# Key projection, attention-times-values and gate-logit matmuls issued as four 32-column tiles of the TensorE array

A Trainium2 kernel in raw Bass, reviewed for correctness before it was run.

## The reference

~~~python
import numpy as np
import jax
import jax.numpy as jnp
def _softmax(x, axis=-1):
    return jax.nn.softmax(x, axis=axis)
def _gelu(x):
    return jax.nn.gelu(x, approximate=True)
def _silu(x):
    return jax.nn.silu(x)
def _sigmoid(x):
    return jax.nn.sigmoid(x)
def _layernorm(x, axis=-1, eps=1e-05):
    m = jnp.mean(x, axis=axis, keepdims=True)
    v = jnp.var(x, axis=axis, keepdims=True)
    return (x - m) / jnp.sqrt(v + eps)
def _scatter_add(tgt, idx, src, axis=0):
    return tgt.at[idx].add(src)
def _segment_sum(src, seg, n):
    return jax.ops.segment_sum(src, seg, n)
kernel_name = 'mk_flamingo_gated_d1_seqx_r4_84b567'
def setup_inputs(seed: int=0):
    np.random.seed(seed)
    _w = jnp.asarray
    def _rec_inputs():
        import jax
        import jax.numpy as jnp
        _rk = jax.random.key(seed)
        x = 7.22e-05 + 1 * jax.random.normal(jax.random.fold_in(_rk, 1), (32, 256, 256), jnp.float32)
        _lenS = 256 - jax.random.randint(jax.random.fold_in(_rk, 7), (32,), 0, max(1, 256 // 4) + 1, jnp.int32)
        _lenS2 = 77 - jax.random.randint(jax.random.fold_in(_rk, 8), (32,), 0, max(1, 77 // 4) + 1, jnp.int32)
        _ctx_1024P = jax.random.normal(jax.random.fold_in(_rk, 11), (32, 16, 256), jnp.float32)
        _ctx_1024c = jax.random.dirichlet(jax.random.fold_in(_rk, 511), 0.3 * jnp.ones((16,), jnp.float32), (32, 77))
        _ctx_1024t = jnp.einsum('bsk,bkd->bsd', _ctx_1024c, _ctx_1024P)
        _ctx_1024t = _ctx_1024t * jax.lax.rsqrt(jnp.mean(jnp.square(_ctx_1024t)) + 1e-12) * 0.953939
        ctx_1024 = 4.13588e-05 + 0.999923 * (_ctx_1024t + 0.3 * jax.random.normal(jax.random.fold_in(_rk, 611), (32, 77, 256), jnp.float32))
        _validS = jnp.arange(256)[None, :] < _lenS[:, None]
        _validS2 = jnp.arange(77)[None, :] < _lenS2[:, None]
        _causal = jnp.tril(jnp.ones((256, 256), dtype=bool))
        mask_BxS2_ik0 = jnp.where(jnp.broadcast_to(_validS2[:, :], (32, 77)), 0, 1).astype(jnp.int32)
        _g = jax.random.normal(jax.random.fold_in(_rk, 9001), (2, 1), jnp.float32)
        _g = jnp.sign(_g) * jnp.maximum(jnp.abs(_g), 1.0) + (_g == 0) * 1.0
        g_xattn = _g[0]
        g_ffn = _g[1]
        return (x, ctx_1024, mask_BxS2_ik0, g_xattn, g_ffn)
    x, ctx_1024, mask_BxS2_ik0, g_xattn, g_ffn = _rec_inputs()
    def _L0_xattn_setup():
        import jax, jax.numpy as jnp
        import numpy as np
        HID_DIM = 256
        N_HEADS = 16
        HEAD_DIM = HID_DIM // N_HEADS
        def _split_heads(x, B):
            return x.reshape(B, -1, N_HEADS, HEAD_DIM).transpose(0, 2, 1, 3)
        key = jax.random.key(seed)
        ks = jax.random.split(key, 12)
        B, S, D = (4, 512, HID_DIM)
        sc = 1.0 / np.sqrt(D)
        inp = {'query': jax.random.normal(ks[0], (B, S, D), jnp.float32), 'key': jax.random.normal(ks[1], (B, S, D), jnp.float32), 'value': jax.random.normal(ks[2], (B, S, D), jnp.float32), 'mask': jax.random.randint(ks[3], (B, S), 0, 2, jnp.int32), 'Wq': jax.random.normal(ks[4], (D, D), jnp.float32) * sc, 'bq': jnp.zeros((D,), jnp.float32), 'Wk': jax.random.normal(ks[5], (D, D), jnp.float32) * sc, 'bk': jnp.zeros((D,), jnp.float32), 'Wv': jax.random.normal(ks[6], (D, D), jnp.float32) * sc, 'bv': jnp.zeros((D,), jnp.float32), 'Wfc': jax.random.normal(ks[7], (D, D), jnp.float32) * sc, 'bfc': jnp.zeros((D,), jnp.float32)}
        return inp
    _L0_xattn_all = _L0_xattn_setup()
    _L0_xattn_in = {k: v for k, v in _L0_xattn_all.items() if k in ('Wq', 'bq', 'Wk', 'bk', 'Wv', 'bv', 'Wfc', 'bfc')}
    del _L0_xattn_all
    def _L0_ffn_setup():
        import jax, jax.numpy as jnp
        import numpy as np
        NUM_EXPERTS = 8
        TOP_K = 2
        key = jax.random.key(seed)
        ks = jax.random.split(key, 5)
        B, L, E, H, N = (2, 512, 256, 512, NUM_EXPERTS)
        return {'x': jax.random.normal(ks[0], (B, L, E), dtype=jnp.float32), 'gate_kernel': jax.random.normal(ks[1], (E, N), dtype=jnp.float32) / np.sqrt(E), 'w0_kernel': jax.random.normal(ks[2], (N, E, H), dtype=jnp.float32) / np.sqrt(E), 'w1_kernel': jax.random.normal(ks[3], (N, E, H), dtype=jnp.float32) / np.sqrt(E), 'wo_kernel': jax.random.normal(ks[4], (N, H, E), dtype=jnp.float32) / np.sqrt(H)}
    _L0_ffn_all = _L0_ffn_setup()
    _L0_ffn_in = {k: v for k, v in _L0_ffn_all.items() if k in ('gate_kernel', 'w0_kernel', 'w1_kernel', 'wo_kernel')}
    del _L0_ffn_all
    return {'x': x, 'ctx_1024': ctx_1024, 'mask_BxS2_ik0': mask_BxS2_ik0, 'g_xattn': g_xattn, 'g_ffn': g_ffn, 'L0_xattn_Wq': _L0_xattn_in['Wq'], 'L0_xattn_bq': _L0_xattn_in['bq'], 'L0_xattn_Wk': _L0_xattn_in['Wk'], 'L0_xattn_bk': _L0_xattn_in['bk'], 'L0_xattn_Wv': _L0_xattn_in['Wv'], 'L0_xattn_bv': _L0_xattn_in['bv'], 'L0_xattn_Wfc': _L0_xattn_in['Wfc'], 'L0_xattn_bfc': _L0_xattn_in['bfc'], 'L0_ffn_gate_kernel': _L0_ffn_in['gate_kernel'], 'L0_ffn_w0_kernel': _L0_ffn_in['w0_kernel'], 'L0_ffn_w1_kernel': _L0_ffn_in['w1_kernel'], 'L0_ffn_wo_kernel': _L0_ffn_in['wo_kernel']}
def reference(x, ctx_1024, mask_BxS2_ik0, g_xattn, g_ffn, L0_xattn_Wq, L0_xattn_bq, L0_xattn_Wk, L0_xattn_bk, L0_xattn_Wv, L0_xattn_bv, L0_xattn_Wfc, L0_xattn_bfc, L0_ffn_gate_kernel, L0_ffn_w0_kernel, L0_ffn_w1_kernel, L0_ffn_wo_kernel):
    import jax
    import jax.numpy as jnp
    def _L0_xattn_ref(query, key, value, mask, Wq, bq, Wk, bk, Wv, bv, Wfc, bfc):
        import jax, jax.numpy as jnp
        import numpy as np
        HID_DIM = 256
        N_HEADS = 16
        HEAD_DIM = HID_DIM // N_HEADS
        def _split_heads(x, B):
            return x.reshape(B, -1, N_HEADS, HEAD_DIM).transpose(0, 2, 1, 3)
        B = query.shape[0]
        Q = _split_heads(query @ Wq.T + bq, B)
        K = _split_heads(key @ Wk.T + bk, B)
        V = _split_heads(value @ Wv.T + bv, B)
        scale = jnp.sqrt(jnp.float32(HEAD_DIM))
        energy = jnp.einsum('bhqd,bhkd->bhqk', Q, K) / scale
        energy = jnp.where(mask[:, None, None, :] == 0, jnp.float32(-10000000000.0), energy)
        attention = jax.nn.softmax(energy, axis=-1)
        x = jnp.einsum('bhqk,bhkd->bhqd', attention, V)
        x = x.transpose(0, 2, 1, 3).reshape(B, -1, HID_DIM)
        return x @ Wfc.T + bfc
    def _L0_ffn_ref(x, gate_kernel, w0_kernel, w1_kernel, wo_kernel):
        import jax, jax.numpy as jnp
        import numpy as np
        NUM_EXPERTS = 8
        TOP_K = 2
        B, L, E = x.shape
        gate_logits = jnp.einsum('ble,en->bln', x, gate_kernel)
        top_k_weights, top_k_indices = jax.lax.top_k(gate_logits, TOP_K)
        softmax_probs = jax.nn.softmax(top_k_weights.astype(jnp.float32), axis=-1)
        weights = jnp.zeros_like(gate_logits)
        b_idx = jnp.arange(B)[:, None, None]
        l_idx = jnp.arange(L)[:, None]
        weights = weights.at[b_idx, l_idx, top_k_indices].set(softmax_probs)
        layer_w0 = jnp.einsum('ble,neh->blnh', x, w0_kernel)
        layer_w1 = jnp.einsum('ble,neh->blnh', x, w1_kernel)
        layer_mult = jax.nn.silu(layer_w0) * layer_w1
        intermediate = jnp.einsum('blnh,nhe->blne', layer_mult, wo_kernel)
        output = jnp.einsum('blne,bln->ble', intermediate, weights)
        return output
    x = x + jnp.tanh(g_xattn[0]) * _L0_xattn_ref(_layernorm(x, axis=-1), ctx_1024, ctx_1024, mask_BxS2_ik0, L0_xattn_Wq, L0_xattn_bq, L0_xattn_Wk, L0_xattn_bk, L0_xattn_Wv, L0_xattn_bv, L0_xattn_Wfc, L0_xattn_bfc)
    x = x + jnp.tanh(g_ffn[0]) * _L0_ffn_ref(_layernorm(x, axis=-1), L0_ffn_gate_kernel, L0_ffn_w0_kernel, L0_ffn_w1_kernel, L0_ffn_wo_kernel)
    return x
_drawn_inputs = setup_inputs
def setup_inputs(seed=0):
    import zlib
    import numpy as np
    out = dict(_drawn_inputs(seed))
    spreads = {'L0_xattn_bq': (0.0, 0.1),
     'L0_xattn_bk': (0.0, 0.1),
     'L0_xattn_bv': (0.0, 0.1),
     'L0_xattn_bfc': (0.0, 0.1)}
    factors = {}
    for name, (base, spread) in spreads.items():
        noise = np.random.default_rng([zlib.crc32(name.encode()), seed]).standard_normal(out[name].shape)
        drawn = base * np.exp(spread * noise) if base else spread * noise
        out[name] = jnp.asarray(drawn.astype(out[name].dtype))
    for name, factor in factors.items():
        out[name] = (out[name] * factor).astype(out[name].dtype)
    return out
~~~

## The kernel before

This version passed the check below.

Parts that the change does not touch are left out, as marked.

~~~python
from contextlib import ExitStack
import concourse.bass as bass
from concourse import mybir
F32 = mybir.dt.float32
BF16 = mybir.dt.bfloat16
F32R = mybir.dt.float32r
I32 = mybir.dt.int32
U32 = mybir.dt.uint32
U16 = mybir.dt.uint16
ALU = mybir.AluOpType
ACT = mybir.ActivationFunctionType
AX_X = mybir.AxisListType.X
P = 128
EPS = 1e-5
MASKED = -1e10
TOP_K = 2
ROW = 2
def flamingo_gated_layer(nc, x, ctx_in, mask, g_xattn, g_ffn, Wq, bq, Wk, bk, Wv, bv, Wfc, bfc,
                         gate_kernel, w0, w1, wo, out):
    B, S, D = x.shape
    K2 = ctx_in.shape[1]
    HD = 16
    H = D // HD
    QT = S // P
    NT = B * QT
    DC = D // P
    E, _, F = w0.shape
    FC = F // P
    scale = float(HD) ** -0.5
    assert QT == 2 and DC == 2 and B % 4 == 0
    HC = P // HD
    ROWS = 32
    HP = ROWS // HD
    RG = P // ROWS
    HB = HP * DC
    S_BANKS = [(n, h, HB) for n, h in enumerate(range(0, H, HB))]
    PAIR = HP * K2
    assert len(S_BANKS) == RG == 4 and HB * K2 <= 512
    HK = H * K2
    CH = -(-HK // P)
    first_head = [min(P * c // K2, H - 3) for c in range(CH)]
    VW = HD + 1
    T_GROUPS = [(0, 4), (4, 8), (8, CH)]
    REGION = NT + 1
    MOE_T = NT * TOP_K + E - 1
    SPARE = MOE_T - NT * TOP_K
    RW = D + ROW
    routed = nc.dram_tensor("routed_rows", [(E * REGION + SPARE) * P, RW], F32, kind="Internal").ap()
# ... lines 49 to 51 left out
    NQ = E * DC
    SLOTS = E - 1
    RING = SLOTS * DC
    HALF_UP = NT
    T1 = 20
    T2 = MOE_T - 2
    QW = 2 * F + FC // DC * D
    FR = QW // F
    assert FR == 3 and FC // DC * D == F and NQ == B // 2
    EARLY = 2 * DC
    split_w = nc.dram_tensor("split_weights", [NQ, P, 2 * QW], F32, kind="Internal").ap()
    with ExitStack() as ctx, ExitStack() as attention:
        memory = ctx
        def sb(name, shape, dt=F32):
            return memory.enter_context(nc.sbuf_tensor(name, shape, dt))
        def ps(name, shape, dt=F32):
            return ctx.enter_context(nc.psum_tensor(name, shape, dt))
        def sem(name):
            return ctx.enter_context(nc.semaphore(name))
# ... lines 71 to 92 left out
        W_NAMES = ("wk", "wq", "wv", "wfc")
        wT = {n: sb(f"{n}T", [P, DC, D]) for n in W_NAMES}
        gate_sb = sb("gate_sb", [P, DC, E])
        bias = sb("bias", [P, 3, DC])
        bfc_rows = sb("bfc_rows", [P, D])
# ... lines 98 to 107 left out
        pick_key = sb("pick_key", [K2, 3 * K2], BF16)
        head_i = sb("head_i", [P, CH, H], I32)
        head_f = sb("head_f", [P, CH, H])
        head_lt = sb("head_lt", [P, CH, H])
        head_of = sb("head_of", [P, CH, 3])
        token_id = sb("token_id", [P, NT])
        token_i = sb("token_i", [P, NT], I32)
# ... lines 115 to 125 left out
        xnT = sb("xnT", [P, DC, S])
        ctxT = sb("ctxT", [P, DC, K2])
        vparts = sb("vparts", [K2, 3, D], BF16)
        vrest = sb("vrest", [K2, D])
# ... lines 130 to 135 left out
        mrow = sb("mrow", [P, 2, K2], BF16)
        vbd = sb("vbd", [P, 2, CH, 3, VW])
        prob = sb("prob", [P, 2, CH * P])
        probT = sb("probT", [P, CH, P])
        mx = sb("mx", [P, 2, H])
        rden = sb("rden", [P, H])
# ... lines 142 to 156 left out
        rows = sb("rows", [P, 4, TOP_K, RW])
        xn2T = sb("xn2T", [P, DC, P])
        gated = sb("gated", [P, 3 * E])
        logit, ranks = gated[:, 0:E], gated[:, E:3 * E]
# ... lines 161 to 198 left out
        psA = ps("psA", [P, 512])
        psB = ps("psB", [P, 512])
        psK = psB[:, H * VW:H * VW + DC * K2]
        psLR, psL, psR = psT[:, D:D + 3 * E], psT[:, D:D + E], psT[:, D + E:D + 3 * E]
        psY = psG[:, D:2 * D]
        assert H * VW + DC * K2 <= 512 and E == 8
        raw_in, const_in, bfc_in, gates_in = [sem(f"raw_in{n}") for n in range(4)], sem("const_in"), sem("bfc_in"), sem("gates_in")
        mask_in, staged, wq_sb = [sem("mask_in0"), sem("mask_in1")], sem("staged"), sem("wq_sb")
# ... lines 207 to 238 left out
        CONST_LOADS = 3 * DC
        FIRST = 2 * K2
        N_IOTA = 9
        UNR = 2
        LOOPS = B // UNR
        PEELED = 2
# ... lines 245 to 252 left out
        TURN = 8
        LAG = 3
        LOADED = 3 * TURN
# ... lines 256 to 315 left out
        by_quarter = nc.dram_tensor("biases_by_quarter", [2, DC, P], F32, kind="Internal").ap()
        block = ctx.enter_context(nc.Block())
        @block.sync
        def _(sp):
# ... lines 320 to 327 left out
            sp.dma_start(mask_sb[:, FIRST:B * K2], mask_row[:, FIRST:B * K2].to_broadcast([P, B * K2 - FIRST])).then_inc(mask_in[1], 16)
            sp.dma_start(gate_sb[:], gate_kernel.rearrange("(c p) e -> p c e", p=P)).then_inc(gate_in, 16)
            sp.wait_ge(dv_const, 1)
            sp.dma_start(out[NT * P:NT * P + P, :], pad_rows[:, 0:D]).then_inc(pad_out, 16)
# ... lines 332 to 400 left out
        def _(gp):
            gp.memset(ident[:], 0.0).then_inc(iota_done, 1)
            gp.wait_ge(iota_done, 1)
            gp.affine_select(out=ident[:], in_=ident[:], compare_op=ALU.not_equal, fill=1.0, base=0,
                             pattern=[[-1, P]], channel_multiplier=1).then_inc(ident_done, 1)
            gp.iota(head_i[:], [[P, CH], [-K2, H]], base=0, channel_multiplier=1).then_inc(iota_done, 1)
            gp.iota(own_i[:], [[-HD, HC]], base=0, channel_multiplier=1).then_inc(iota_done, 1)
            gp.iota(token_i[:], [[P, NT]], base=0, channel_multiplier=1).then_inc(iota_done, 1)
# ... lines 409 to 426 left out
            def mask_keys(b, u):
                after(gp, *([(s_ps, RG * QT * (b - 1))] if known(b, 2) else []))
                gp.tensor_copy(mrow[:, u], masked[:, bass.ds(b * K2, K2)]).then_inc(mrow_done, 1)
            def residual(b, u, n):
# ... lines 431 to 549 left out
        def _(act):
            for n, v in enumerate((bq, bk)):
                act.dma_start(by_quarter[n].rearrange("c (j q) -> c j q", j=RG), v.rearrange("(j c q) -> c j q", c=DC, q=ROWS)).then_inc(staged, 16)
            act.dma_start(mask_sb[:, 0:FIRST], mask_row[:, 0:FIRST].to_broadcast([P, FIRST])).then_inc(mask_in[0], 16)
            act.dma_start(gates[:, 0:1], gx.to_broadcast([P, 1])).then_inc(gates_in, 16)
# ... lines 555 to 563 left out
            def w_evac(n, bank):
                act.wait_ge(wT_ps[n], 1)
                act.copy(wT[W_NAMES[n]][:].rearrange("p c d -> p (c d)"), bank).then_inc(wT_sb, 1)
            def ctx_evac(b):
                act.wait_ge(ctxT_ps, b + 1)
                if known(b, 1):
                    act.wait_ge(v_nat, b)
                act.copy(ctxT[:].rearrange("p c k -> p (c k)"), psK[:, 0:DC * K2]).then_inc(ctxT_sb, 1)
            def norm_1(b, u):
                act.wait_ge(rstd1, b + 1)
# ... lines 574 to 584 left out
            def t_evac(i, g):
                c0, c1 = T_GROUPS[g]
                act.wait_ge(t_ps, 3 * i + g + 1)
                if known(i, 1) and g == 0:
                    act.wait_ge(o_ps, i)
                act.copy(probT[:, c0:c1].rearrange("p c q -> p (c q)"), psT[:, 0:(c1 - c0) * P]).then_inc(t_sb, 1)
            def exp_scores(i, t):
                act.wait_ge(s_sub, i + 1)
# ... lines 593 to 598 left out
            def n2_evac(i):
                act.wait_ge(n2T_ps, i + 1)
                act.copy(xn2T[:].rearrange("p c q -> p (c q)"), psG[:, 0:D]).then_inc(n2T_sb, 1)
            def gated_evac(i):
                if i is not NT:
# ... lines 604 to 628 left out
            def spread_keys(b, u):
                act.wait_ge(k_sb, b + 1)
                if known(b, 2):
                    act.wait_ge(s_ps, RG * QT * (b - 1))
                for s in range(HP):
                    act.activation(kbd[:, u, :, :, s].rearrange("p a c k -> p (a c) k"), kT2[:].bitcast(F32).rearrange("p a c k -> p (a c) k"), ACT.Copy,
# ... lines 635 to 649 left out
            for c in range(DC):
                m = act.copy(wT["wk"][:, c].rearrange("p (c j q) -> p j c q", c=DC, j=RG),
                             banks4[:, 0, c * D:(c + 1) * D].rearrange("p (j c q) -> p j c q", c=DC, j=RG))
            m.then_inc(wT_sb, 1)
            x_evac(0)
# ... lines 655 to 762 left out
            def y_evac(t, u, q):
                act.wait_ge(ey_ps, t + 1)
                if known(t, 4):
                    act.wait_ge(added[u % 2], 16 * (q * (TURN // 2) + u // 2 - 1))
                act.activation(ey[:, u % 4], psB[:, D:2 * D], ACT.Copy, scale=ewt[:, u % 8:u % 8 + 1]).then_inc(ey_low, 1)
            last_q = range((E - 1) * DC, NQ)
            def fetch_last_up():
# ... lines 770 to 807 left out
        def _(dve):
# ... lines 809 to 812 left out
            dve.memset(ones[:], 1.0).then_inc(valid_done, 1)
            dve.memset(share[:], 1.0 / ROWS).then_inc(valid_done, 1)
            dve.memset(one_e[:], 1.0).then_inc(valid_done, 1)
            def stats_1(b, u, n, part):
# ... lines 817 to 840 left out
            dve.tensor_scalar(base[:], expert_f[:, 0], float(REGION * P), None, ALU.mult).then_inc(valid_done, 1)
            dve.memset(prob[:, :, HK:CH * P], 0.0).then_inc(valid_done, 1)
            dve.wait_ge(valid_done, 17)
            dve.scalar_tensor_tensor(out=own[:], in0=own_f[:], scalar=-0.5, in1=own_lt[:], op0=ALU.is_gt, op1=ALU.mult).then_inc(valid_done, 1)
# ... lines 845 to 851 left out
            dve.tensor_reduce(own2[:], own[:].rearrange("p (j s) -> p s j", s=HP), AX_X, ALU.add).then_inc(valid_done, 1)
            for c in range(CH):
                dve.tensor_copy(head_of[:, c], head_f[:, c, first_head[c]:first_head[c] + 3]).then_inc(valid_done, 1)
            dve.wait_ge(valid_done, 23 + CH)
            for u in range(2):
                dve.tensor_copy(vbd[:, u, :, :, HD], head_of[:]).then_inc(valid_done, 1)
            dve.wait_ge(valid_done, 25 + CH)
            dve.engine_nop().then_inc(dv_const, 1)
            dve.wait_ge(wT_ps[1], 1)
            for c in range(DC):
                m = dve.tensor_copy(wT["wq"][:, c].rearrange("p (c j q) -> p j c q", c=DC, j=RG),
                                    banks4[:, 1, c * D:(c + 1) * D].rearrange("p (j c q) -> p j c q", c=DC, j=RG))
                m.then_inc(wq_sb, 1)
            dve.wait_ge(const_in, 16 * CONST_LOADS)
            def late_constants():
# ... lines 867 to 871 left out
                dve.tensor_scalar(bfc_rows[:], bfc_rows[:], tanhg[:, 0:1], None, ALU.mult).then_inc(valid_done, 1)
                dve.wait_ge(valid_done, 28 + CH)
                dve.engine_nop().then_inc(dv_const, 1)
            def biased_low(dst, ps_part, bias_part, high):
# ... lines 876 to 880 left out
            def k_evac(b):
# ... lines 882 to 884 left out
                for a in range(DC):
                    dve.scalar_tensor_tensor(out=kT[:, a], in0=psK[:, a * K2:(a + 1) * K2], scalar=bias[:, 1, a:a + 1],
                                             in1=valid[:, bass.ds(b * K2, K2)], op0=ALU.add, op1=ALU.mult).then_inc(k_raw, 1)
            def k_low(b):
# ... lines 889 to 897 left out
            def v_evac(b, u):
                dve.wait_ge(v_ps, b + 1)
                dve.tensor_tensor(vbd[:, u, :, :, 0:HD].rearrange("p c h d -> p (c h) d"),
                                  psA[:, 0:CH * 3 * HD].rearrange("p (n d) -> p n d", d=HD),
                                  head_of[:].rearrange("p c (h o) -> p (c h) o", o=1).to_broadcast([P, CH * 3, HD]), ALU.mult).then_inc(v_sb, 1)
            S_ALL = psS[:, 0:RG, 0:HB * K2].rearrange("p n (h k) -> p n h k", k=K2)
            def s_largest(i, t):
                dve.wait_ge(s_ps, RG * (i + 1))
                dve.tensor_reduce(mx[:, t].rearrange("p (n h) -> p n h", n=RG), S_ALL, AX_X, ALU.max).then_inc(s_max, 1)
            def s_shift(i, t):
                dve.wait_ge(s_max, i + 1)
                dve.tensor_tensor(prob[:, t, 0:HK].rearrange("p (n h k) -> p n h k", n=RG, k=K2), S_ALL,
                                  mx[:, t].rearrange("p (n h o) -> p n h o", n=RG, o=1).to_broadcast([P, RG, HB, K2]),
                                  ALU.subtract).then_inc(s_sub, 1)
            def o_norm(i, part):
                ov = psB[:, 0:H * VW].rearrange("p (h d) -> p h d", d=VW)
                if part == 0:
                    dve.wait_ge(o_ps, i + 1)
# ... lines 916 to 1069 left out
                    v_evac(b + 1, 1 - u)
                if known(i + 1, 1):
                    stats_2(i, 0, 0)
            batches(dve, batch)
            def route(i):
                choose(i, i % QT, 0)
                choose(i, i % QT, 1)
                free_rows(i - 1, 0)
                choose(i, i % QT, 2)
                free_rows(i - 1, 1)
                choose(i, i % QT, 3)
                place(i - 1, (i - 1) % 4, 0)
                choose(i, i % QT, 4)
                place(i - 1, (i - 1) % 4, 1)
                choose(i, i % QT, 5)
                place(i - 1, (i - 1) % 4, 2)
            stats_2(NT - 2, 0, 1)
            residual_1(NT - 1, 1, 1, B - 1)
            for part in range(2):
                stats_2(NT - 1, 1, part)
            for i in range(NT - 3, NT):
                route(i)
            for part in range(2):
                free_rows(NT - 1, part)
            for part in range(3):
                place(NT - 1, 3, part)
            dve.wait_ge(base_done, NT)
            steps = [0]
            def step(m):
                m.then_inc(tab, 1)
                steps[0] += 1
                dve.wait_ge(tab, steps[0])
            step(dve.tensor_copy(base_i[:], base[:]))
            step(dve.tensor_tensor(cnt_f[:], base[:], region0[:], ALU.subtract))
            step(dve.tensor_scalar(cnt_f[:], cnt_f[:], float(P - 1), None, ALU.add))
            step(dve.tensor_copy(cnt_i[:], cnt_f[:]))
            step(dve.tensor_scalar(nt_i[:], cnt_i[:], P.bit_length() - 1, None, ALU.logical_shift_right))
            step(dve.tensor_copy(nt_f[:], nt_i[:]))
            step(dve.tensor_tensor_scan(tend[:], one_e[:], nt_f[:], 0.0, ALU.mult, ALU.add))
            step(dve.tensor_scalar(skip[:], nt_f[:], -1.0, float(REGION), ALU.mult, ALU.add))
            step(dve.tensor_tensor(past[:], tile_f[:].rearrange("p (t o) -> p t o", o=1).to_broadcast([P, MOE_T, E]),
                                   tend[:].rearrange("p (o e) -> p o e", o=1).to_broadcast([P, MOE_T, E]), ALU.is_ge))
            step(dve.tensor_reduce(texp[:], past[:], AX_X, ALU.add))
            step(dve.tensor_scalar(texp2[:], texp[:], float(E - 1), None, ALU.min))
            step(dve.tensor_scalar(tup_i[:], texp2[:], float(2 * 16 * DC), float(2 * 16 * DC), ALU.mult, ALU.add))
            step(dve.scalar_tensor_tensor(out=tslot_i[:], in0=texp2[:], scalar=SLOTS - 0.5, in1=texp2[:], op0=ALU.is_lt, op1=ALU.mult))
            step(dve.tensor_tensor(past[:], past[:], skip[:].rearrange("p (o e) -> p o e", o=1).to_broadcast([P, MOE_T, E]), ALU.mult))
            step(dve.tensor_reduce(tblk[:], past[:], AX_X, ALU.add))
            step(dve.tensor_tensor(tblk[:], tblk[:], tile_f[:], ALU.add))
            step(dve.tensor_copy(tblk_i[:], tblk[:]))
            dve.engine_nop().then_inc(tab_done, 1)
            step(dve.tensor_scalar(tneed[:], texp2[:], SLOTS - 0.5, float(2 * 16 * DC), ALU.is_ge, ALU.mult))
            step(dve.tensor_tensor(tdown_i[:], tneed[:], tup_i[:], ALU.add))
            step(dve.tensor_scalar(tneed[:], texp[:], E - 0.5, None, ALU.is_ge))
            step(dve.tensor_tensor(texp2[:, 1:MOE_T], texp[:, 1:MOE_T], texp[:, 0:MOE_T - 1], ALU.not_equal))
            step(dve.tensor_tensor(tneed[:, 1:MOE_T], tneed[:, 1:MOE_T], texp2[:, 1:MOE_T], ALU.max))
            step(dve.tensor_tensor(tneed[:, 1:MOE_T], tneed[:, 1:MOE_T], pair_f[:, 0:MOE_T - 1], ALU.add))
            step(dve.tensor_scalar(tadd_i[:, 0:MOE_T - 1], tneed[:, 1:MOE_T], 16.0, None, ALU.mult))
            dve.engine_nop().then_inc(tab_done, 1)
            def glu(t, u):
                dve.wait_ge(h1_ps, t + 1)
                dve.wait_ge(hs_done, t + 1)
                dve.tensor_tensor(hs[:], banks4[:, 2 + u % 2], hs[:], ALU.mult).then_inc(hg_done, 1)
            def low(t, u, src):
                dve.wait_ge(hgT_hi, t + 1)
                dve.tensor_tensor(hgT[:, u % 2, 1].rearrange("p c q -> p (c q)"), src, hgT[:, u % 2, 0].rearrange("p c q -> p (c q)").bitcast(F32),
                                  ALU.subtract).then_inc(hgT_lo, 1)
            def halves(t, u):
                dve.wait_ge(hg_done, t + 1)
                if known(t, T1 + 2):
                    dve.wait_ge(hT_done, t - T1 - 1)
                dve.tensor_copy(hs16[:, u % 2], hs[:].bitcast(U16).rearrange("p (f s) -> p s f", s=2)).then_inc(hs16_done, 1)
            def words(t, u, q):
                dve.wait_ge(hT_in[u % 2], 16 * (q * (TURN // 2) + u // 2 + 1 - T1 // 2))
                if known(t, T1 + 1):
                    dve.wait_ge(hgT_lo, t)
                dve.tensor_copy(hT[:].bitcast(U16).rearrange("p c (q s) -> p s c q", s=2), hT16[:, u % 2].rearrange("p (s c) q -> p s c q", s=2)).then_inc(hT_done, 1)
            def e_low(t, u, q):
                dve.wait_ge(etT_hi, t + 1)
                dve.tensor_tensor(etT[:, u % 2, 1].rearrange("p c q -> p (c q)"), psG[:, 0:D],
                                  etT[:, u % 2, 0].rearrange("p c q -> p (c q)").bitcast(F32), ALU.subtract).then_inc(etT_lo, 1)
                if known(t, 8):
                    dve.wait_ge(added[u % 2], 16 * (q * (TURN // 2) + u // 2 - 3))
                dve.tensor_copy(eid[:, u % 8:u % 8 + 1], et[:, u % 2, D:D + 1]).then_inc(eid_done, 1)
                dve.tensor_copy(ewt[:, u % 8:u % 8 + 1], et[:, u % 2, D + 1:D + 2]).then_inc(eid_done, 1)
            def y_sum(t, u):
                dve.wait_ge(ey_low, t + 1)
                dve.scalar_tensor_tensor(out=ey[:, u % 4], in0=psB[:, 0:D], scalar=ewt[:, u % 8:u % 8 + 1], in1=ey[:, u % 4],
                                         op0=ALU.mult, op1=ALU.add).then_inc(ey_done, 1)
            e_low(0, 0, 0)
            def tile(t, u, q):
                for lag in rounds(t):
                    if lag == 1:
                        low(t - 1, u - 1, psT[:])
                    else:
                        words(t - 2, u - 2, q)
                        if rounds(t) == [2] and below(t, MOE_T - 1):
                            e_low(t + 1, u + 1, q)
                        low(t - 2, u - 2, hT[:].rearrange("p c q -> p (c q)"))
                if rounds(t) != [2] and below(t, MOE_T - 1):
                    e_low(t + 1, u + 1, q)
                glu(t, u)
                if not on_pe(t):
                    halves(t, u)
                for lag in downs(t):
                    y_sum(t - lag, u - lag)
            tiles(dve, tile)
            low(MOE_T - 1, (MOE_T - 1) % TURN, psT[:])
            y_sum(MOE_T - 1, (MOE_T - 1) % TURN)
        @block.tensor
        def _(pe):
            pe.wait_ge(ident_done, 2)
            def w_T(n):
                pe.wait_ge(raw_in[n], 16)
                for c in range(DC):
                    for o in range(DC):
                        m = pe.transpose(banks4[:, n, (c * DC + o) * P:(c * DC + o + 1) * P], raw[:, n, o, c * P:(c + 1) * P], ident[:])
                m.then_inc(wT_ps[n], 1)
            PARTS = ((0, 0), (0, 1), (1, 0))
            def ctx_T(b, u, n):
                pe.wait_ge(ctx_in_s[u], 16 * (n + 1))
                if known(b, 1):
                    pe.wait_ge(k_raw, DC * b)
                for c in range(DC):
                    m = pe.transpose(psK[:, c * K2:(c + 1) * K2], cb[:, u, c * P:(c + 1) * P], ident[0:K2, 0:K2])
                m.then_inc(ctxT_ps, 1)
            def keys(b):
                pe.wait_ge(ctxT_sb, b + 1)
                for a in range(2):
                    for c in range(DC):
                        m = pe.matmul(psK[:, a * K2:(a + 1) * K2], wT["wk"][:, c, a * P:(a + 1) * P], ctxT[:, c], start=(c == 0), stop=(c == DC - 1))
                m.then_inc(k_ps, 1)
            def x_T(b):
                pe.wait_ge(xn_done, QT * (b + 1))
                if known(b, 1):
                    pe.wait_ge(v_sb, b)
                for c in range(DC):
                    for t in range(QT):
                        m = pe.transpose(psA[:, c * S + t * P:c * S + (t + 1) * P], xn[:, t, c * P:(c + 1) * P], ident[:])
                m.then_inc(xT_ps, 1)
            def queries(b, a):
                pe.wait_ge(xT_sb, b + 1)
                for c in range(DC):
                    m = pe.matmul(psA[:, a * S:(a + 1) * S], wT["wq"][:, c, a * P:(a + 1) * P], xnT[:, c], start=(c == 0), stop=(c == DC - 1))
                if a == DC - 1:
                    m.then_inc(q_ps, 1)
            def values(b):
                pe.wait_ge(q_lo, DC * (b + 1))
                for c in range(DC):
                    m = pe.matmul(psA[0:K2, 0:D], ctxT[:, c], wT["wv"][:, c], start=(c == 0), stop=(c == DC - 1))
                m.then_inc(v_nat, 1)
            def flatten_values(b):
                pe.wait_ge(v_part, 3 * (b + 1))
                for j in range(CH):
                    s = P * j % K2
                    h = first_head[j]
                    for n in range(3):
                        m = pe.matmul(psA[:, j * 3 * HD:(j + 1) * 3 * HD], pick_key[:, s:s + P], vparts[:, n, h * HD:(h + 3) * HD], start=(n == 0), stop=(n == 2))
                m.then_inc(v_ps, 1)
            def scores(i, u, t, b):
                pe.wait_ge(q_lo, DC * (b + 1))
                pe.wait_ge(kbd_done, 2 * (b + 1))
                pe.wait_ge(mrow_done, b + 1)
                if known(i, 1):
                    pe.wait_ge(s_sub, i)
                for j in range(RG):
                    r0 = j * ROWS
                    pe.matmul(psS[:, j, 0:HB * K2], share[r0:r0 + ROWS], mrow[r0:r0 + ROWS, u].rearrange("p (o k) -> p o k", o=1).to_broadcast([ROWS, HB, K2]),
                              start=True, stop=False, skip_group_check=True)
                for q_part, k_part in PARTS:
                    for c in range(DC):
                        for j in range(RG):
                            r0 = j * ROWS
                            m = pe.matmul(psS[:, j, c * PAIR:(c + 1) * PAIR], qT[r0:r0 + ROWS, u, q_part, c, t * P:(t + 1) * P],
                                          kbd[r0:r0 + ROWS, u, k_part, c].rearrange("p h k -> p (h k)"),
                                          start=False, stop=True, skip_group_check=True)
                            if (q_part, k_part) == PARTS[-1] and c == DC - 1:
                                m.then_inc(s_ps, 1)
            def prob_T(i, t, g):
                c0, c1 = T_GROUPS[g]
                if g == 0:
                    pe.wait_ge(p_done, i + 1)
                if known(3 * i + g, 1):
                    pe.wait_ge(t_sb, 3 * i + g)
                if g == 0 and known(i, 3):
                    pe.wait_ge(l_cp, i - 2)
                for c in range(c0, c1):
                    m = pe.transpose(psT[:, (c - c0) * P:(c - c0 + 1) * P], prob[:, t, c * P:(c + 1) * P], ident[:])
                m.then_inc(t_ps, 1)
            def attend(i, u, b, g):
                pe.wait_ge(t_sb, 3 * i + g + 1)
                if g == 0:
                    pe.wait_ge(v_sb, b + 1)
                    if known(i, 1):
                        pe.wait_ge(o_sb, i)
                for c in range(*T_GROUPS[g]):
                    h = first_head[c]
                    m = pe.matmul(psB[:, h * VW:(h + 3) * VW], probT[:, c], vbd[:, u, c].rearrange("p h d -> p (h d)"),
                                  start=(c == 0), stop=(c == CH - 1), skip_group_check=True)
                if g == 2:
                    m.then_inc(o_ps, 1)
            def o_T(i):
                pe.wait_ge(o_sb, i + 1)
                if known(i, 1):
                    pe.wait_ge(x1_done, i)
                for c in range(DC):
                    m = pe.transpose(psY[:, c * P:(c + 1) * P], on[:, c * P:(c + 1) * P], ident[:])
                m.then_inc(oT_ps, 1)
            def project(i):
                pe.wait_ge(oT_sb, DC * (i + 1))
                if known(i, 1):
                    pe.wait_ge(n2T_sb, i)
                for c in range(DC):
                    m = pe.matmul(psY, onT[:, c], wT["wfc"][:, c], start=(c == 0), stop=(c == DC - 1))
                m.then_inc(y_ps, 1)
            def n2_T(i, u4):
                pe.wait_ge(xn2_done, i + 1)
                if below(i, NT - 1):
                    pe.wait_ge(oT_sb, DC * (i + 2))
                else:
                    pe.wait_ge(x1_done, NT)
                for c in range(DC):
                    m = pe.transpose(psG[:, c * P:(c + 1) * P], rows[:, u4, 0, c * P:(c + 1) * P], ident[:])
                m.then_inc(n2T_ps, 1)
            def gate(i):
                pe.wait_ge(n2T_sb, i + 1)
                for c in range(DC):
                    m = pe.matmul(psL, xn2T[:, c], gate_sb[:, c], start=(c == 0), stop=(c == DC - 1))
                m.then_inc(g_ps, 1)
            def rank(i):
                pe.wait_ge(l_any, i + 1)
                pe.matmul(psR[:, 0:E], upper[:], chosen_any[:], start=True, stop=True)
                pe.matmul(psR[:, E:2 * E], ones[:], chosen_any[:], start=True, stop=True).then_inc(r_ps, 1)
            ctx_T(0, 0, 0)
            w_T(0)
            x_T(0)
            w_T(1)
            w_T(2)
            pe.wait_ge(wT_sb, 1)
            keys(0)
            pe.wait_ge(wq_sb, DC)
            queries(0, 0)
            queries(0, 1)
            w_T(3)
            pe.wait_ge(wT_sb, 2)
            values(0)
            pe.wait_ge(dv_const, 2)
            pe.wait_ge(wT_sb, 3)
            scores(0, 0, 0, 0)
            flatten_values(0)
            ctx_T(1, 1, 0)
            pe.wait_ge(gate_in, 16)
            keys(1)
            x_T(1)
            prob_T(0, 0, 0)
            scores(1, 0, 1, 0)
            def batch(b, u, n):
                more, more2 = below(b, B - 1), below(b, B - 2)
                i, u4 = b * QT, u * QT
                if known(i, 1):
                    o_T(i - 1)
                prob_T(i, 0, 1)
                if more:
                    queries(b + 1, 0)
                    queries(b + 1, 1)
                prob_T(i, 0, 2)
                if more:
                    pe.wait_ge(k_raw, DC * (b + 2))
                attend(i, u, b, 0)
                if known(i, 2):
                    n2_T(i - 2, (u4 - 2) % 4)
                attend(i, u, b, 1)
                attend(i, u, b, 2)
                if known(i, 1):
                    project(i - 1)
                if known(i, 2):
                    gate(i - 2)
                if known(i, 3):
                    rank(i - 3)
                if more:
                    values(b + 1)
                prob_T(i + 1, 1, 0)
                if more2:
                    pe.wait_ge(o_sb, i + 1)
                    ctx_T(b + 2, u, n + 1)
                if more:
                    scores(i + 2, 1 - u, 0, b + 1)
                if known(i + 1, 1):
                    o_T(i)
                prob_T(i + 1, 1, 1)
                if more2:
                    pe.wait_ge(ctxT_sb, b + 3)
                attend(i + 1, u, b, 0)
                if more:
                    flatten_values(b + 1)
                prob_T(i + 1, 1, 2)
                if known(i + 1, 2):
                    n2_T(i - 1, (u4 - 1) % 4)
                attend(i + 1, u, b, 1)
                attend(i + 1, u, b, 2)
                if known(i + 1, 1):
                    project(i)
                if known(i + 1, 3):
                    rank(i - 2)
                if known(i + 1, 2):
                    gate(i - 1)
                if more2:
                    pe.wait_ge(o_sb, i + 2)
                    keys(b + 2)
                if more:
                    prob_T(i + 2, 0, 0)
                if more2:
                    x_T(b + 2)
                if more:
                    scores(i + 3, 1 - u, 1, b + 1)
            batches(pe, batch)
            o_T(NT - 1)
            n2_T(NT - 2, 2)
            project(NT - 1)
            gate(NT - 2)
            rank(NT - 3)
            n2_T(NT - 1, 3)
            pe.wait_ge(l_cp, NT - 1)
            gate(NT - 1)
            rank(NT - 2)
            pe.wait_ge(l_cp, NT)
            rank(NT - 1)
            pe.wait_ge(tab_done, 1)
            def e_T(t, u, h):
                pe.wait_ge(et_in[u % 2], 16 * (h + 1))
                if known(t, 1):
                    pe.wait_ge(etT_lo, t)
                for c in range(DC):
                    m = pe.transpose(psG[:, c * P:(c + 1) * P], et[:, u % 2, c * P:(c + 1) * P], ident[:])
                m.then_inc(etT_ps, 1)
            w_of = w_all[:].rearrange("p (e c) s r f -> p e (c s r f)", c=DC)
            def weight(e, c, part, run, first=0, n=F):
                at = ((c * 2 + part) * FR + run) * F + first
                return w_of[:, bass.ds(e, 1), at:at + n].rearrange("p o f -> p (o f)")
            wo_of = w_all[:].rearrange("p (e c) s r f -> p e c s r f", c=DC)
            def weight_pair(e, c):
                return wo_of[:, bass.ds(e, 1), c // 2, :, 2, c % 2 * D:(c % 2 + 1) * D].rearrange("p o s d -> p (o s) d")
            def up(t, u, e, n, bank, done):
                steps = [(a, w, c) for a, w in PARTS for c in range(DC)]
                for j, (a, w, c) in enumerate(steps):
                    if n == 0 and (a, c) == (1, 0):
                        pe.wait_ge(etT_lo, t + 1)
                    m = pe.matmul(banks4[:, bank], etT[:, u % 2, a, c], weight(e, c, w, n), start=(j == 0), stop=(j == len(steps) - 1))
                m.then_inc(done, 1)
            def g_T(t):
                pe.wait_ge(hg_done, t + 1)
                if t == T2:
                    pe.wait_ge(hgT_lo, T1)
                elif known(t, 1):
                    pe.wait_ge(hgT_lo, t)
                for c in range(FC):
                    m = pe.transpose(psT[:, c * P:(c + 1) * P], hs[:, c * P:(c + 1) * P], ident[:])
                m.then_inc(hgT_ps, 1)
            def down(t, u, e):
# ... lines 1429 to 1434 left out
                for c in range(FC):
                    pe.matmul(psB[:, 0:2 * D], hgT[:, u % 2, 0, c], weight_pair(e, c), start=(c == 0), stop=False, skip_group_check=True)
                pe.wait_ge(hgT_lo, t + 1)
                for c in range(FC):
                    m = pe.matmul(psB[:, 0:D], hgT[:, u % 2, 1, c], weight(e, c // 2, 0, 2, c % 2 * D, D), start=False, stop=(c == FC - 1), skip_group_check=True)
                m.then_inc(ey_ps, 1)
            def weights_under_way(t):
# ... lines 1442 to 1487 left out
_INS = ["x", "ctx_1024", "mask_BxS2_ik0", "g_xattn", "g_ffn",
# ... lines 1489 to 1491 left out
def kernel(**inputs):
# ... lines 1493 to 1498 left out
    for name in _INS:
        a = _np.ascontiguousarray(inputs[name])
        arrays[f"in_{name}_dram"] = a
        args.append(nc.dram_tensor(f"in_{name}_dram", a.shape, _mybir.dt.from_np(a.dtype), kind="ExternalInput").ap())
    B, S, D = inputs["x"].shape
    args.append(nc.dram_tensor("out_0_dram", (B * S + P, D), F32, kind="ExternalOutput").ap())
# ... lines 1505 to 1508 left out
~~~

## The change

Three fp32 products have a short moving operand beside a 128-column stationary operand: `keys` (77 columns), `attend` (51) and `gate` (8). Each of their matmuls is cut into four, one per 32-column strip of the array, so that each loads a quarter of the stationary operand and writes one 32-partition quadrant of the same PSUM range. Loading one strip can then overlap work on another. The sums, layouts, semaphore counts and consumers are meant to stay as they were.

~~~diff
--- before.py
+++ after.py
@@ -1196,9 +1196,12 @@
             def keys(b):
                 pe.wait_ge(ctxT_sb, b + 1)
                 for a in range(2):
                     for c in range(DC):
-                        m = pe.matmul(psK[:, a * K2:(a + 1) * K2], wT["wk"][:, c, a * P:(a + 1) * P], ctxT[:, c], start=(c == 0), stop=(c == DC - 1))
+                        for j in range(RG):
+                            r0 = j * ROWS
+                            m = pe.matmul(psK[r0:r0 + ROWS, a * K2:(a + 1) * K2], wT["wk"][:, c, a * P + r0:a * P + r0 + ROWS], ctxT[:, c],
+                                          start=(c == 0), stop=(c == DC - 1), skip_group_check=True)
                 m.then_inc(k_ps, 1)
             def x_T(b):
                 pe.wait_ge(xn_done, QT * (b + 1))
                 if known(b, 1):
@@ -1263,10 +1266,12 @@
                     if known(i, 1):
                         pe.wait_ge(o_sb, i)
                 for c in range(*T_GROUPS[g]):
                     h = first_head[c]
-                    m = pe.matmul(psB[:, h * VW:(h + 3) * VW], probT[:, c], vbd[:, u, c].rearrange("p h d -> p (h d)"),
-                                  start=(c == 0), stop=(c == CH - 1), skip_group_check=True)
+                    for j in range(RG):
+                        r0 = j * ROWS
+                        m = pe.matmul(psB[r0:r0 + ROWS, h * VW:(h + 3) * VW], probT[:, c, r0:r0 + ROWS], vbd[:, u, c].rearrange("p h d -> p (h d)"),
+                                      start=(c == 0), stop=(c == CH - 1), skip_group_check=True)
                 if g == 2:
                     m.then_inc(o_ps, 1)
             def o_T(i):
                 pe.wait_ge(o_sb, i + 1)
@@ -1293,9 +1298,11 @@
                 m.then_inc(n2T_ps, 1)
             def gate(i):
                 pe.wait_ge(n2T_sb, i + 1)
                 for c in range(DC):
-                    m = pe.matmul(psL, xn2T[:, c], gate_sb[:, c], start=(c == 0), stop=(c == DC - 1))
+                    for j in range(RG):
+                        r0 = j * ROWS
+                        m = pe.matmul(psL[r0:r0 + ROWS], xn2T[:, c, r0:r0 + ROWS], gate_sb[:, c], start=(c == 0), stop=(c == DC - 1), skip_group_check=True)
                 m.then_inc(g_ps, 1)
             def rank(i):
                 pe.wait_ge(l_any, i + 1)
                 pe.matmul(psR[:, 0:E], upper[:], chosen_any[:], start=True, stop=True)
~~~

## The check

The check is the build for the chip, then a run in the instruction-level simulator with its race detector on. The run must end, and the outputs must be finite and agree with the reference within bounds. The ways it can end:

A. it passes
B. a data race: two accesses to the same memory (SBUF, PSUM or DRAM) that nothing orders, a PSUM bank conflict among them
C. a semaphore race: a wait that different increments can meet, or an increment or clear that is not ordered with a wait and can change what the wait sees
D. deadlock or hang: instructions wait on each other for ever, whether the build finds the cycle, the simulator stops, or the run times out
E. NaN or inf turns up in an output or on the way
F. wrong values: finite, but they differ from the reference by more than the check allows
G. a read of memory that was never written or still holds another tile's data, or an access out of bounds
H. the build refuses the kernel: no space, an operand or instruction that the hardware rules do not allow, or a check of the builder such as low-precision accumulation
I. the chip stops the program with an error

## The review, before the run

**Indices.** `RG = 4` and `ROWS = 32`, so `r0` is 0, 32, 64 and 96 and the strips cover all 128 output partitions once. In `keys`, output partition `r0+q` of half `a` takes stationary column `a*P + r0 + q`, the column it took before. `attend` pairs `probT[:, c, r0:r0+ROWS]` with `psB[r0:r0+ROWS, ...]`, and `gate` pairs `xn2T[:, c, r0:r0+ROWS]` with `psL[r0:r0+ROWS]`. The moving operands and the contraction over 128 partitions are unchanged, so the numerics are too.

**Written bits.** This is the first real risk, since four accumulation groups are now open in one bank at once. The Trainium skill's PSUM page says a starting matmul clears the bits of its bank only in the 32-partition quadrants it writes, and that groups in different quadrants are independent. Each strip is exactly one quadrant.

- `attend`: K2 = 77, H = 16, CH = 10. Chunk 0 writes heads 0–2 and chunk 1 starts at head 128//77 = 1, so heads 1 and 2 must accumulate. All four strips start at `c == 0`, before any strip reaches chunk 1. Later heads find cleared bits and overwrite, as before. A clear that reached across quadrants would lose strips 0–2 here and give wrong values.
- `keys`: the second half's start clears bits of the finished first half in the same quadrant. The data stays and nothing more accumulates there.
- `gate`: `rank` starts in the same `psT` bank, but only before or after a whole `gate` group.
- No other PE write to `psB` falls between the three `attend` groups. `n2_T` writes `psG`, `flatten_values` writes `psA` and `prob_T` writes `psT`.

**Bank sharing with readers.** `psK` is columns 272–425 of `psB` and `attend` uses 0–271. The guards remain: `pe.wait_ge(k_raw, DC * (b + 2))` before the first `attend`, `pe.wait_ge(o_sb, i + 1)` before `ctx_T`, `pe.wait_ge(ctxT_sb, b + 3)` before the second `attend`, and `pe.wait_ge(o_sb, i + 2)` before `keys`. `gate` follows `attend` group 2, which waits for `t_sb`, so ScalarE has finished reading `psT`.

**Counts.** `k_ps` and `g_ps` still rise once per call and `o_ps` once per tile, on the last matmul (`j = 3`, final `c`). No wait changes value.

**Completion across strips.** This place deserves the least trust. The one increment must vouch for strips 0–2 as well as strip 3. The row-tiled `scores` gives each of its four tiles its own `m.then_inc(s_ps, 1)` and waits for `RG * (i + 1)`, which may hint that tiles were once treated separately. If strips counted as unordered, `k_evac`, `o_norm` and `gated_evac` would race with strips 0–2, as would ScalarE's refill of `probT` after `o_ps`. Against that, the skill's TensorE page reports that matmuls of different tiles start and end in program order and that one increment on the last tile is sound. The four strips also have equal length. `w_T` and `ctx_T` already rely on one last increment for full-array operations.

**Legality.** Output starts of 0/32/64/96 with 32 columns are legal column tiles. Different column tiles may write one bank at the same time, which different row tiles of one tiling mode may not do in one quadrant of it. The operands of the three products are declared plain F32, so the skill's note about float32r forcing the whole column group does not apply. `skip_group_check=True` is on all three, so the group check should not object to four open groups in a bank. K = 128 starts at partition 0.

**Uninitialised data and size.** Every quadrant of every range read later is written. The change adds about 30 matmuls per `attend` tile, 12 per `keys` and 6 per `gate`, with no new wait and so no new cycle.

Chances: A 0.64, B 0.16, C 0.01, D 0.01, E 0.01, F 0.06, G 0.01, H 0.08, I 0.02.

Forecast: A.

## The result

The version passed the check. It also gave the right result on a Trainium2 chip.

## Which parts matter

Each of these was run through the same check:

- the change without its part at lines 1200 to 1200 (from `m = pe.matmul(psK[:, a * K2:(a + 1) * K2], wT["wk"][:, c, a * P:(a + 1`) of the kernel before: passed the check
- the change without its part at lines 1267 to 1268 (from `m = pe.matmul(psB[:, h * VW:(h + 3) * VW], probT[:, c], vbd[:, u, c].r`) of the kernel before: passed the check
- the change without its part at lines 1297 to 1297 (from `m = pe.matmul(psL, xn2T[:, c], gate_sb[:, c], start=(c == 0), stop=(c `) of the kernel before: passed the check

## Why

The version passed in the simulator and gave the right result on a Trainium2 chip. Three further runs, each with one of the three parts left out, also passed. So no part is needed to make another correct, and each pair works together.

**Coverage.** With `RG = 4` and `ROWS = 32`, `r0` takes 0, 32, 64 and 96. Each strip cuts the stationary columns and the output partitions by the same 32: `probT[:, c, r0:r0 + ROWS]` goes to `psB[r0:r0 + ROWS, ...]`. In `keys` the half's offset stays in the column index, `a * P + r0`. Writing `r0` alone there would have given the second half the first half's weights and so wrong values (not run).

**Written bits in `attend`.** This is the tightest place, because all ten chunks (CH = 10) sum into one range of `psB`. `first_head` is 0, 1, 3, 4, 6, 8, 9, 11, 13, 13, so neighbouring chunks share heads and must add.

Only `c == 0` carries the start, and the start goes out once for each `j`. By the rule the review cites, a start clears the bits of the bank only in the quadrants it writes. Each strip is exactly one quadrant, so its start cannot touch another strip's sums.

A start written as `c == 0 and j == 0` would have cleared quadrant 0 alone. The other three strips could then have added onto the previous tile's sums (not run).

**Other starts in the same bank.** `psK` is columns 272 to 425 of `psB`, so `ctx_T` writes that bank and the starts of `keys` clear bits there too. In code order neither stands between the three `attend` groups of a tile. In `batch`, `pe.wait_ge(o_sb, i + 1)` stands before `ctx_T` and `pe.wait_ge(o_sb, i + 2)` before `keys`, so the attention sums have been read by then. `pe.wait_ge(k_raw, DC * (b + 2))` and `pe.wait_ge(ctxT_sb, b + 3)` hold `attend` until the readers of `psK` are done. The change moved none of these lines.

**`keys` and `gate`.** In `keys` the start of half `a = 1` clears the bits of half 0 in the same quadrant. Half 0 is complete by then, and clearing bits leaves its data in place. In `gate` the strips run within one call, and `rank` comes wholly before or after it.

**Counts.** `m.then_inc(k_ps, 1)`, `m.then_inc(o_ps, 1)` and `m.then_inc(g_ps, 1)` stay outside the new loops, so `k_ps` and `g_ps` rise once per call and `o_ps` once per tile, in group 2, as before. Putting the `o_ps` increment inside the `j` loop of group 2 would have added 8 per tile (two chunks, four strips). `dve.wait_ge(o_ps, i + 1)` would then have passed too early (not run).

**Completion.** The single increment sits on strip 3 of the last step and stands for all four strips. This needs matmuls in different column strips to finish in issue order, which is what the page the review cites reports. The race detector raised nothing, and the chip's values agree.

**Not settled.** No run isolates the completion order or the per-quadrant clear. Whether the detector treats strips as ordered by rule, or would flag an increment on an earlier strip, is not shown. Nothing above shows whether the kernel became faster. Several readers, such as the bodies of `k_evac` and `gated_evac`, are only partly printed.

## On a chip

A simulator pass alone leaves open whether silicon clears written bits per bank and quadrant as modelled, and whether one increment on the last strip really covers the other three. The skill pages the review cites report both as measured on trn2, and this version's right result on a Trainium2 chip agrees; nothing shown tells how many runs or inputs that was.

## The review in hindsight

The forecast was right. The deciding step was the one on written bits: it took the overlap of chunks 0 and 1 at heads 1 and 2, saw that all four strips start at `c == 0`, and checked that each strip is exactly one quadrant. It also went through the PE writes between the `attend` groups instead of assuming there were none.

The doubt about one increment for four strips was named as the weakest place and kept 0.16 on B. The hint drawn from `scores` was weak. Those are row tiles that each write their own slice `psS[:, j, ...]` (a bank each, going by the name `S_BANKS`; the declaration is not printed), so a separate increment for each says little about column strips in one bank.

One check was thin. For `gate` it closed only the ScalarE read of the transposed probabilities. The reuse of `psL` itself was not traced. In the loop it appears to lean on `pe.wait_ge(l_cp, i - 2)` in `prob_T` group 0, which comes before the next `gate`. The change left that line alone, so the conclusion did not suffer.

## What to carry to other kernels

When a matmul is split into column strips of the array, check that each strip covers whole 32-partition quadrants and that every strip carries its own start on the first accumulation step, unless an earlier start left the bits of its columns clear or, on trn2, PSUM was memset to 0 and no matmul starts. Then check that no other start in the same bank and quadrant falls inside a strip's group, and that the one increment still sits on the last strip of the last step, as often as before. Stationary columns and output partitions must be cut by the same offset, with any outer offset kept.
